# A change to a kernel

A Trainium2 kernel in raw Bass. Each change is traced through the code before it is run; then its result is given, and at the end why.

## The inputs

From the reference program:

~~~python
kernel_name = 'mk_seq_preln_d1_jaxref_r8_23dd58'
~~~

The reference program's inputs, by name, type and shape:

~~~text
L0_attn_hidden: float32 [8, 512, 128]
L0_attn_w_norm_in: float32 [128]
L0_attn_w_in_proj: float32 [128, 1544]
L0_attn_conv_w: float32 [256, 1, 4]
L0_attn_conv_b: float32 [256]
L0_attn_w_dt: float32 [8, 256]
L0_attn_b_dt: float32 [256]
L0_attn_A_log: float32 [8]
L0_attn_D: float32 [8]
L0_attn_w_norm_out: float32 [256]
L0_attn_w_out_proj: float32 [256, 128]
L0_ffn_gate_w: float32 [128, 4]
L0_ffn_gate_b: float32 [4]
L0_ffn_sw1: float32 [2, 128, 512]
L0_ffn_sb1: float32 [2, 512]
L0_ffn_sw2: float32 [2, 512, 128]
L0_ffn_sb2: float32 [2, 128]
L0_ffn_rw1: float32 [4, 128, 512]
L0_ffn_rb1: float32 [4, 512]
L0_ffn_rw2: float32 [4, 512, 128]
L0_ffn_rb2: float32 [4, 128]
~~~

## The kernel

This version passes the check below. Parts that the changes do not touch are left out, as marked.

~~~python
from contextlib import ExitStack
import numpy as np
import concourse.bass as bass
from concourse import mybir
ALU = mybir.AluOpType
ACT = mybir.ActivationFunctionType
AX_X = mybir.AxisListType.X
F32 = mybir.dt.float32
F32R = mybir.dt.float32r
BF16 = mybir.dt.bfloat16
P = 128
NCH = 4
SEQ = NCH * P
DI = 256
NB = DI // P
NH = 8
NP = NH // 2
HD = DI // NH
NS = 64
NG = 6
NE = 4
NF = 4
NBLK = NG * NF
TAPS = 4
RING = 3
LAG = 2
CHUNKS_FROM = 12
LATE = 4
LN_EPS = 1e-5
RMS_EPS = float(np.finfo(np.float32).eps)
CLAMP = 30.0
MASKED = -1e30
Z0, DT0, X0, B0, C0, WCOLS = 0, 256, 512, 768, 1280, 1792
def nth(s, per, k):
    if isinstance(s, int) and s * per + k <= 0:
        return None
    return s * per + k
def is_seq(s, n):
    return isinstance(s, int) and s == n
def build(nc, a, out):
# ... lines 41 to 43 left out
    with ExitStack() as ctx:
        def sb(name, shape, dt=F32):
            return ctx.enter_context(nc.sbuf_tensor(name, shape, dt))
        def sem(name):
            return ctx.enter_context(nc.semaphore(name))
        bank = [ctx.enter_context(nc.psum_tensor(f"bank{i}", [P, 512], F32)) for i in range(8)]
        HID = bank[0:2]
        FOUT = bank[2]
        TR = bank[3]
        MAIN = bank[4:8]
        TR_BF = TR[:, 0:256].bitcast(BF16)
# ... lines 55 to 66 left out
        BT = sb("BT", [P, NP, SEQ])
        CT = sb("CT", [P, NP, SEQ])
# ... lines 69 to 75 left out
        b2r = cols[:, 26:30]
        conv_b = cols[:, 30:32]
        wn_in = cols[:, 32:33]
        wn_out = cols[:, 33:35]
        b2sh = sb("b2sh", [P, 1])
        b2sum = sb("b2sum", [P, 1])
        conv_w = sb("conv_w", [P, NB, TAPS])
        w_dt = sb("w_dt", [NH, DI])
        wdtT = sb("wdtT", [NH, P])
# ... lines 85 to 98 left out
        def late_part(n):
            used[0] += n
            return late[:, used[0] - n:used[0]]
        w1h = sb("w1h", [P, NG, 512], F32R)
        w1l = sb("w1l", [P, NG, 512], F32R)
        w2h = sb("w2h", [P, NG, NF, P], F32R)
        w2l = sb("w2l", [P, NG, NF, P], F32R)
        x_in = sb("x_in", [P, NCH, P])
        st1 = sb("st1", [P, NCH, 6])
        mv1 = sb("mv1", [P, NCH, 2])
        v1 = sb("v1", [P, 2, NCH])
        rs1 = sb("rs1", [P, 2, NCH])
        one_rs = sb("one_rs", [P, NCH])
        mean_rs = sb("mean_rs", [P, NCH])
        hn = sb("hn", [P, NCH, P])
        xr = sb("xr", [P, NCH, P])
        hTh = sb("hTh", [P, SEQ], F32R)
        hTl = sb("hTl", [P, SEQ], F32R)
        xpad = sb("xpad", [P, NB, TAPS - 1 + SEQ])
        cv = sb("cv", [P, NB, SEQ])
        xs = sb("xs", [P, NCH, DI])
        sz = sb("sz", [P, NCH, DI])
        dtv = sb("dtv", [P, NCH, DI])
        sp = sb("sp", [P, NCH, DI])
        dsum = sb("dsum", [P, NCH * NH])
        dta = sb("dta", [P, NCH * NH])
        ecs = sb("ecs", [P, NCH, NH])
        tdx = sb("tdx", [P, NCH, NP])
        rem1 = sb("rem1", [P, NCH, NH])
        rem2 = sb("rem2", [P, NCH, NH])
        lparts = sb("lparts", [P, NCH, 3, NH], BF16)
        lT = sb("lT", [3 * NH, SEQ], BF16)
        btok = sb("btok", [P, NP * P])
        decay = sb("decay", [P, 2, NP, P])
        mg = sb("mg", [P, 2, NP, P])
        xw = sb("xw", [P, NP, 2, HD])
        xd = sb("xd", [P, DI])
        state = sb("state", [P, NP, 2 * HD])
# ... lines 137 to 142 left out
        rstd = sb("rstd", [P, NCH])
        yT = sb("yT", [P, NB, SEQ])
        x1 = late_part(NCH * P).rearrange("p (c d) -> p c d", c=NCH)
        st2 = sb("st2", [P, NCH, 6])
# ... lines 147 to 150 left out
        fn = late_part(NCH * P).rearrange("p (c d) -> p c d", c=NCH)
        fTh = sb("fTh", [P, SEQ], F32R)
        fTl = sb("fTl", [P, SEQ], F32R)
        lg = sb("lg", [P, NCH, NE])
        gmax = sb("gmax", [P, NCH])
# ... lines 156 to 164 left out
        gparts = sb("gparts", [P, NCH, 3, NE], BF16)
        gT = sb("gT", [3 * NE, SEQ], BF16)
        wbc = late_part(NE * SEQ).rearrange("p (e t) -> p e t", e=NE)
        act_f = late_part(RING * SEQ).rearrange("p (r t) -> p r t", r=RING)
        act_h = sb("act_h", [P, RING, SEQ], F32R)
        act_l = sb("act_l", [P, RING, SEQ], F32R)
        acc = late_part(SEQ)
        term = late_part(SEQ)
        out_t = late_part(NCH * P).rearrange("p (c d) -> p c d", c=NCH)
        def f(ap):
            return ap.bitcast(F32)
# ... lines 176 to 182 left out
        ln1_mv = sem("ln1_mv")
        ln1_v = sem("ln1_v")
        ln1_rs = sem("ln1_rs")
        hn_ready = sem("hn_ready")
        hnT_psum = sem("hnT_psum")
        hTh_ready = sem("hTh_ready")
        hTl_ready = sem("hTl_ready")
        xr_scales = sem("xr_scales")
        xr_ready = sem("xr_ready")
        proj_psum = sem("proj_psum")
        xpad_ready = sem("xpad_ready")
        sz_ready = sem("sz_ready")
        dtv_ready = sem("dtv_ready")
        b_ready = sem("b_ready")
        c_ready = sem("c_ready")
        c2_ready = sem("c2_ready")
        conv_step = sem("conv_step")
        xtok_psum = sem("xtok_psum")
        xs_ready = sem("xs_ready")
        dt_clamped = sem("dt_clamped")
        dt_exp = sem("dt_exp")
        dt_log = sem("dt_log")
        dt_steps = sem("dt_steps")
        lcs_psum = sem("lcs_psum")
        ecs_ready = sem("ecs_ready")
        lpart_steps = sem("lpart_steps")
        lT_psum = sem("lT_psum")
        lT_ready = sem("lT_ready")
        seg_psum = sem("seg_psum")
        decay_ready = sem("decay_ready")
        btok_psum = sem("btok_psum")
        btok_ready = sem("btok_ready")
        g_psum = sem("g_psum")
        mg_ready = sem("mg_ready")
        xw_ready = sem("xw_ready")
# ... lines 218 to 236 left out
        fT_psum = sem("fT_psum")
        fTh_ready = sem("fTh_ready")
# ... lines 239 to 248 left out
        hid_psum = sem("hid_psum")
# ... lines 250 to 269 left out
        def block_at(i, prev, older):
            q, b = (older, NBLK - LATE + i) if i < LATE else (prev, i - LATE)
            return None if q is None or i < 0 else (q, b)
        def at(k):
            return slice(k * P, (k + 1) * P)
        @block.sync
        def _(sp_eng):
            src = [a["sb1"].rearrange("n (b p) -> (n b) p", p=P), a["rb1"].rearrange("n (b p) -> (n b) p", p=P),
                   a["sb2"], a["rb2"], a["conv_b"].rearrange("(b p) -> b p", p=P),
                   a["w_norm_in"].rearrange("(b p) -> b p", p=P), a["w_norm_out"].rearrange("(b p) -> b p", p=P)]
            sp_eng.dma_start(x_in[:], x_dram[0]).then_inc(x_loaded, 16)
# ... lines 281 to 290 left out
            sp_eng.dma_start(gw[:], a["gate_w"]).then_inc(small_in, 16)
            sp_eng.dma_start(conv_w[:], a["conv_w"].rearrange("(b p) one k -> p b (one k)", p=P)).then_inc(small_in, 16)
            sp_eng.dma_start(w_out_raw[:], a["w_out_proj"].rearrange("(b p) o -> p b o", p=P)).then_inc(small_in, 16)
            sp_eng.dma_start(wf_raw[:, 0, 0:2, :], a["sw1"].rearrange("n d f -> d n f")).then_inc(wf_in, 16)
# ... lines 295 to 299 left out
            def body(s, prev, older):
                if s is not None and not is_seq(s, n_seq - 1):
                    sp_eng.wait_ge(xr_ready, nth(s, 4, 4))
                    sp_eng.dma_start(x_in[:], x_dram[s + 1]).then_inc(x_loaded, 16)
                if older is not None:
                    sp_eng.wait_ge(out_ready, nth(older, 1, 1))
                    sp_eng.dma_start(out_dram[older], out_t).then_inc(out_stored, 16)
# ... lines 307 to 309 left out
        def _(pe):
            mm = nc.tensor.matmul
            def split(dst, stat_h, stat_l, mov_h, mov_l):
                mm(dst, stat_h, mov_l, start=True, stop=False)
                mm(dst, stat_l, mov_h, start=False, stop=False)
                return mm(dst, stat_h, mov_h, start=False, stop=True)
            def hn_transposes(s):
                if (v := nth(s, 4, -1)) is not None:
                    pe.wait_ge(yT_ready, v)
                for c in range(NCH):
                    pe.wait_ge(hn_ready, nth(s, 4, c + 1))
                    ins = nc.tensor.transpose(TR[:, at(c)], hn[:, c, :], ident[:])
                ins.then_inc(hnT_psum, 1)
            def proj(s, j):
                dst = MAIN[j % 4]
                pe.wait_ge(hTl_ready, nth(s, 1, 1))
                if is_seq(s, 0) and j in (0, 2):
                    pe.wait_ge(weights_set, 1 + j // 2)
                if j == 0 and (v := nth(s, 4, 0)) is not None:
                    pe.wait_ge(yz_ready, v)
                if j == 1 and (v := nth(s, 8, 0)) is not None:
                    pe.wait_ge(decay_ready, v)
                if j == 2 and (v := nth(s, 4, 0)) is not None:
                    pe.wait_ge(x1_ready, v)
                if j in (4, 5):
                    pe.wait_ge(xpad_ready, nth(s, 2, j - 3))
                if j in (6, 7, 8, 9):
                    pe.wait_ge(dtv_ready, nth(s, 4, j - 5))
                if j >= 10:
                    dst = MAIN[j - 10]
                    last, k = ((b_ready, 3), (b_ready, 4), (xs_ready, 1), (xs_ready, 2))[j - 10]
                    pe.wait_ge(last, nth(s, 2 if last is xs_ready else 4, k))
                if j < 2:
                    ins = split(dst[:], wh[:, X0 + j * P:X0 + (j + 1) * P], wl[:, X0 + j * P:X0 + (j + 1) * P], hTh[:], hTl[:])
                elif j < 6:
                    c = j - 2
                    ins = split(dst[:], hTh[:, at(c)], hTl[:, at(c)], wh[:, 0:512], wl[:, 0:512])
                else:
                    k = B0 + (j - 6) * P
                    ins = split(dst[:], wh[:, k:k + P], wl[:, k:k + P], hTh[:], hTl[:])
                ins.then_inc(proj_psum, 1)
            def x_tokens(s, i):
                pe.wait_ge(b_ready, nth(s, 4, i + 1))
                if i == 0:
                    pe.wait_ge(conv_step, nth(s, 8, 8))
                for j in range(2):
                    for b in range(NB):
                        ins = nc.tensor.transpose(MAIN[2 + i][:, at(2 * j + b)], cv[:, b, at(2 * i + j)], ident[:])
                ins.then_inc(xtok_psum, 1)
            def lcs(s, prev, older):
                if older is not None:
                    pe.wait_ge(out_ready, nth(older, 1, 1))
                elif prev is not None:
                    pe.wait_ge(gate_logits, nth(prev, 3, 1))
                if is_seq(s, 0):
                    pe.wait_ge(tables_set, 14)
                pe.wait_ge(dt_steps, nth(s, 3, 3))
                mm(TR[:, 0:32], upto[:], dta[:], start=True, stop=True)
                mm(TR[:, 32:64], ones[:], dta[:], start=True, stop=True).then_inc(lcs_psum, 1)
            def l_transposes(s):
                pe.wait_ge(ecs_ready, nth(s, 3, 3))
                pe.wait_ge(lpart_steps, nth(s, 5, 5))
                for c in range(NCH):
                    ins = nc.tensor.transpose(TR_BF[0:3 * NH, at(c)], lparts[:, c, :, :].rearrange("p a h -> p (a h)"), ident_bf[:])
                ins.then_inc(lT_psum, 1)
# ... lines 375 to 442 left out
            def out_projection(s):
                pe.wait_ge(mg_ready, nth(s, 8, 8))
                pe.wait_ge(yT_ready, nth(s, 4, 4))
                for c in range(NCH):
                    for b in range(NB):
                        ins = mm(MAIN[2][:, at(c)], yT[:, b, at(c)], w_out[:, b, :], start=(b == 0), stop=(b == NB - 1))
                ins.then_inc(o_psum, 1)
            def f_transposes(s, prev):
                pe.wait_ge(yT_ready, nth(prev, 4, 4))
                for c in range(NCH):
                    pe.wait_ge(fn_ready, nth(prev, 4, c + 1))
                    ins = nc.tensor.transpose(TR[:, at(c)], fn[:, c, :], ident[:])
                ins.then_inc(fT_psum, 1)
            def gate(prev):
                pe.wait_ge(fTl_ready, nth(prev, 1, 1))
                for c in range(NCH):
                    ins = split(TR[:, c * NE:(c + 1) * NE], fTh[:, at(c)], fTl[:, at(c)], gwh[:], gwl[:])
                ins.then_inc(gate_psum, 1)
# ... lines 461 to 475 left out
            def first(prev, b):
                if is_seq(prev, 0) and b == 0:
                    pe.wait_ge(fl_set, 2)
                g, k = divmod(b, NF)
                if (v := nth(prev, NBLK, b - 1)) is not None:
                    pe.wait_ge(act_ready, v)
                if b == 0:
                    pe.wait_ge(fTl_ready, nth(prev, 1, 1))
                split(HID[b % 2][:], w1h[:, g, at(k)], w1l[:, g, at(k)], fTh[:], fTl[:]).then_inc(hid_psum, 1)
            def second(prev, b):
                g, k = divmod(b, NF)
                begins = b in (0, 8, 12, 16, 20)
                ends = b in (7, 11, 15, 19, 23)
                if b == 0:
                    if (v := nth(prev, 4, 0)) is not None:
                        pe.wait_ge(term_ready, v)
                if b == 8:
                    pe.wait_ge(shared_ready, nth(prev, 1, 1))
                if b in (12, 16, 20):
                    pe.wait_ge(term_ready, nth(prev, 4, b // 4 - 2))
                r = b % RING
                pe.wait_ge(act_l_ready, nth(prev, NBLK, b + 1))
                mm(FOUT[:], w2h[:, g, k, :], act_l[:, r, :], start=begins, stop=False)
                mm(FOUT[:], w2l[:, g, k, :], act_h[:, r, :], start=False, stop=False)
                mm(FOUT[:], w2h[:, g, k, :], act_h[:, r, :], start=False, stop=ends).then_inc(second_done, 1)
            def out_transposes(prev, older):
                if prev is not None:
                    pe.wait_ge(gate_logits, nth(prev, 3, 1))
                else:
                    pe.wait_ge(fTl_ready, nth(older, 1, 1))
                pe.wait_ge(acc_ready, nth(older, 4, 4))
                for c in range(NCH):
                    ins = nc.tensor.transpose(TR[:, at(c)], acc[:, at(c)], ident[:])
                ins.then_inc(outT_psum, 1)
            def scan_part(s, prev, older, i):
                if i == 0:
                    proj(s, 0)
                    proj(s, 1)
                if i == 2:
                    proj(s, 2)
                    proj(s, 3)
                if i == 3:
                    proj(s, 4)
                if i == 4:
                    proj(s, 5)
                    proj(s, 6)
                    proj(s, 7)
                if i in (5, 6):
                    proj(s, i + 3)
                    x_tokens(s, i - 5)
                if i == 7:
                    proj(s, 10)
                    proj(s, 11)
                if i in (8, 9):
                    proj(s, i + 4)
                if i == 9:
                    lcs(s, prev, older)
                if i == 10:
                    l_transposes(s)
                if i >= CHUNKS_FROM:
                    c, step = divmod(i - CHUNKS_FROM, 3)
                    if step == 0:
                        segments(s, c)
                        if c < NCH - 1:
                            b_tokens(s, c)
                    if step == 1:
                        if c > 0:
                            y_transposes(s, c - 1)
                        gram(s, c, prev)
                    if step == 2:
                        if c == NCH - 1 and not is_seq(s, n_seq - 1):
                            hn_transposes(s + 1)
                        y_product(s, c)
            def body(s, prev, older):
                for i in range(NBLK):
                    if prev is not None:
                        if i == 4:
                            f_transposes(s, prev)
                        if i == 5:
                            gate(prev)
                    if s is not None and i != CHUNKS_FROM:
                        scan_part(s, prev, older, i)
                    if prev is not None:
                        if i == 10:
                            g_transposes(s, prev)
                        if i in (11, 12):
                            weight_rows(s, prev, 2 * i - 22)
                            weight_rows(s, prev, 2 * i - 21)
                    if s is not None and i == CHUNKS_FROM:
                        scan_part(s, prev, older, i)
                    if older is not None and i == 7:
                        out_transposes(prev, older)
                    if new := block_at(i, prev, older):
                        first(*new)
                    if old := block_at(i - LAG, prev, older):
                        second(*old)
                if prev is not None:
                    second(prev, NBLK - LATE - 2)
                if s is not None:
                    y_transposes(s, NCH - 1)
                if prev is not None:
                    second(prev, NBLK - LATE - 1)
                if s is not None:
                    out_projection(s)
            pe.wait_ge(tables_set, 1)
            pe.wait_ge(rows_in, 7 * 16)
            nc.tensor.transpose(MAIN[0][:, 0:35], rows[:], ident[0:35, 0:35]).then_inc(cols_psum, 1)
            hn_transposes(0)
            pe.wait_ge(w_scaled, 1)
            nc.tensor.transpose(MAIN[1][0:NH, 0:P], w_raw[:, 1536:1544], ident[:]).then_inc(wdtT_psum, 1)
            pe.wait_ge(wdtT_set, 1)
            pe.wait_ge(wdt_in, 16)
# ... lines 588 to 590 left out
        def _(act):
            nc.scalar.preload_act_table_set("natural_log_exp_and_others")
            def ffn_high(k):
                if k == 0:
                    act.wait_ge(wf_in, 4 * 16)
                    nc.scalar.copy(w1h[:], wf_raw[:, 0]).then_inc(fh_set, 1)
                else:
                    nc.scalar.copy(w2h[:].rearrange("p n b o -> p (n b o)"), wf_raw[:, 1].rearrange("p n f -> p (n f)"))\
                        .then_inc(fh_set, 1)
            def hT(s):
                act.wait_ge(hnT_psum, nth(s, 1, 1))
                nc.scalar.copy(hTh[:], TR[:]).then_inc(hTh_ready, 1)
            def x_copy(s, b):
                act.wait_ge(proj_psum, nth(s, 14, b + 1))
                nc.scalar.copy(xpad[:, b, TAPS - 1:], MAIN[b][:]).then_inc(xpad_ready, 1)
            def fT(prev):
                act.wait_ge(fT_psum, nth(prev, 1, 1))
                nc.scalar.copy(fTh[:], TR[:]).then_inc(fTh_ready, 1)
            def silu_z(s, c):
                act.wait_ge(proj_psum, nth(s, 14, c + 3))
                nc.scalar.activation(sz[:, c, :], MAIN[(c + 2) % 4][:, 0:DI], ACT.Silu).then_inc(sz_ready, 1)
            def b_copy(s, b):
                act.wait_ge(proj_psum, nth(s, 14, b + 7))
                nc.scalar.copy(BT[:, b, :], MAIN[(b + 2) % 4][:]).then_inc(b_ready, 1)
            def c_copy(s, b):
                act.wait_ge(proj_psum, nth(s, 14, b + 11))
                nc.scalar.copy(CT[:, b, :], MAIN[b][:]).then_inc(c2_ready, 1)
            def silu_x(s, i):
                act.wait_ge(xtok_psum, nth(s, 2, i + 1))
                nc.scalar.activation(xs[:, 2 * i:2 * i + 2, :].rearrange("p c d -> p (c d)"), MAIN[2 + i][:], ACT.Silu)\
                    .then_inc(xs_ready, 1)
            def softplus(s):
                act.wait_ge(dt_clamped, nth(s, 1, 1))
                nc.scalar.activation(sp[:], sp[:], ACT.Exp).then_inc(dt_exp, 1)
                act.wait_ge(dt_exp, nth(s, 1, 1))
                nc.scalar.activation(sp[:], sp[:], ACT.Ln, bias=1.0).then_inc(dt_log, 1)
            def gate_exps(prev):
                act.wait_ge(gate_logits, nth(prev, 3, 3))
                nc.scalar.activation(gexp[:], lg[:], ACT.Exp).then_inc(gate_exp, 1)
            def chunk_decays(s):
                act.wait_ge(lcs_psum, nth(s, 1, 1))
                nc.scalar.activation(ecs[:].rearrange("p c h -> p (c h)"), TR[:, 0:32], ACT.Exp).then_inc(ecs_ready, 1)
                tot = TR[:, 32:64].rearrange("p (c n t) -> p c n t", n=NP, t=2)
                for t in range(2):
                    q = slice(64 * t, 64 * t + 64)
                    nc.scalar.activation(tdx[q, :, :], tot[q, :, :, t], ACT.Exp).then_inc(ecs_ready, 1)
            def weight_copy(prev, e):
                act.wait_ge(wbc_psum, nth(prev, 4, e + 1))
                nc.scalar.copy(wbc[:, e, :], MAIN[3 - e % 2][:]).then_inc(wbc_ready, 1)
# ... lines 640 to 647 left out
            def keep_x1(prev, older):
                if older is not None:
                    act.wait_ge(out_ready, nth(older, 1, 1))
                act.wait_ge(x1_ready, nth(prev, 4, 4))
                nc.scalar.copy(x1_kept[:], x1).then_inc(x1_kept_ready, 1)
            def shared_out(prev):
                act.wait_ge(second_done, nth(prev, NBLK, 8))
                if (v := nth(prev, 1, 0)) is not None:
                    act.wait_ge(outT_psum, v)
                nc.scalar.activation(acc, FOUT[:], ACT.Identity, bias=b2sum[:], scale=0.5).then_inc(shared_ready, 1)
# ... lines 658 to 669 left out
            def y_out(s, c):
                act.wait_ge(yz_ready, nth(s, 4, c + 1))
                nc.scalar.activation(junk[:], yz[:], ACT.Square, accum_out=ssq[:, c:c + 1]).then_inc(ssq_ready, 1)
                act.wait_ge(yT_psum, nth(s, 4, c + 1))
                nc.scalar.copy(yT[:, :, at(c)], TR[:, 0:DI].rearrange("p (b t) -> p b t", t=P)).then_inc(yT_ready, 1)
            def scan_part(s, i):
                if i == 0:
                    x_copy(s, 0)
                    x_copy(s, 1)
                if i == 2:
                    nc.scalar.preload_act_table_set("silu_and_others")
                    silu_z(s, 0)
                    silu_z(s, 1)
                if i in (3, 4):
                    silu_z(s, i - 1)
                if i == 4:
                    b_copy(s, 0)
                    b_copy(s, 1)
                if i in (5, 6):
                    b_copy(s, i - 3)
                    silu_x(s, i - 5)
                if i in (8, 9):
                    c_copy(s, i - 6)
                if i == 9:
                    if is_seq(s, 0):
                        ffn_high(0)
                    chunk_decays(s)
                if i >= CHUNKS_FROM:
                    c, step = divmod(i - CHUNKS_FROM, 3)
                    if step == 0:
                        decays(s, c)
                    if step == 1 and c > 0:
                        y_out(s, c - 1)
                    if step == 2 and c == NCH - 1 and not is_seq(s, n_seq - 1):
                        hT(s + 1)
            def body(s, prev, older):
                for i in range(NBLK):
                    if prev is not None and i == 4:
                        fT(prev)
                    if prev is not None and i in (11, 12):
                        weight_copy(prev, 2 * i - 22)
                        weight_copy(prev, 2 * i - 21)
                    if s is not None:
                        scan_part(s, i)
                    if is_seq(s, 0) and i == 14:
                        ffn_high(1)
                    if prev is not None and i == 9:
                        keep_x1(prev, older)
                    if new := block_at(i, prev, older):
                        relu(*new)
                    if s is not None and i == 6:
                        nc.scalar.preload_act_table_set("natural_log_exp_and_others")
                    if prev is not None and i == 6:
                        gate_exps(prev)
                    if s is not None and i == 6:
                        softplus(s)
                    if prev is not None and i == 7 + LATE + LAG:
                        shared_out(prev)
                if s is not None:
                    y_out(s, NCH - 1)
# ... lines 730 to 743 left out
        def _(dve):
            v_ = nc.vector
            def split_small():
                dve.wait_ge(a_set, 1)
                v_.tensor_scalar(a_neg[:], a_exp[:], -1.0 / HD, None, ALU.mult).then_inc(a_set, 1)
                v_.tensor_copy(gwh[:], gw[:]).then_inc(a_set, 1)
                dve.wait_ge(a_set, 3)
                v_.tensor_tensor(gwl[:], gw[:], f(gwh[:]), ALU.subtract).then_inc(a_set, 1)
                for b in range(NB):
                    v_.tensor_scalar(w_out[:, b, :], w_out_raw[:, b, :], wn_out[:, b:b + 1], None, ALU.mult).then_inc(a_set, 1)
                dve.wait_ge(a_set, 6)
            def norm1(s):
# ... lines 756 to 762 left out
                dve.wait_ge(ln1_mv, nth(s, 4, 4))
                v_.tensor_scalar(v1[:, 0, :], mv1[:, :, 1], LN_EPS, None, ALU.add).then_inc(ln1_v, 1)
                v_.tensor_scalar(v1[:, 1, :], mv1[:, :, 1], 1.0 + RMS_EPS, LN_EPS * RMS_EPS, ALU.mult, ALU.add).then_inc(ln1_v, 1)
            def norm1_apply(s):
                dve.wait_ge(ln1_rs, nth(s, 1, 1))
                if (v := nth(s, 1, 0)) is not None:
                    dve.wait_ge(hnT_psum, v)
                for c in range(NCH):
                    v_.tensor_scalar(hn[:, c, :], x_in[:, c, :], mv1[:, c, 0:1], rs1[:, 1, c:c + 1], ALU.subtract, ALU.mult)\
                        .then_inc(hn_ready, 1)
            def residual(s):
                v_.tensor_scalar(one_rs[:], rs1[:, 0, :], 1.0, None, ALU.add).then_inc(xr_scales, 1)
                v_.tensor_tensor(mean_rs[:], mv1[:, :, 0], rs1[:, 0, :], ALU.mult).then_inc(xr_scales, 1)
                dve.wait_ge(xr_scales, nth(s, 2, 2))
                for c in range(NCH):
                    v_.tensor_scalar(xr[:, c, :], x_in[:, c, :], one_rs[:, c:c + 1], mean_rs[:, c:c + 1], ALU.mult, ALU.subtract)\
                        .then_inc(xr_ready, 1)
            def hT_low(s):
                dve.wait_ge(hTh_ready, nth(s, 1, 1))
                v_.tensor_tensor(hTl[:], TR[:], f(hTh[:]), ALU.subtract).then_inc(hTl_ready, 1)
            def conv(s, b):
                dve.wait_ge(xpad_ready, nth(s, 2, b + 1))
                v_.tensor_scalar(cv[:, b, :], xpad[:, b, 0:SEQ], conv_w[:, b, 0:1], conv_b[:, b:b + 1], ALU.mult, ALU.add)\
                    .then_inc(conv_step, 1)
                for k in range(1, TAPS):
                    dve.wait_ge(conv_step, nth(s, 8, 4 * b + k))
                    v_.scalar_tensor_tensor(cv[:, b, :], xpad[:, b, k:k + SEQ], conv_w[:, b, k:k + 1], cv[:, b, :],
                                            ALU.mult, ALU.add).then_inc(conv_step, 1)
            def dt_add(s, c):
                dve.wait_ge(sz_ready, nth(s, 4, c + 1))
                v_.tensor_tensor(dtv[:, c, :], MAIN[(c + 2) % 4][:, DI:2 * DI], b_dt[:], ALU.add).then_inc(dtv_ready, 1)
            def dt_clamp(s):
                dve.wait_ge(dtv_ready, nth(s, 4, 4))
                v_.tensor_scalar(sp[:], dtv[:], CLAMP, None, ALU.min).then_inc(dt_clamped, 1)
            def dt_decay(s):
                dve.wait_ge(dt_log, nth(s, 1, 1))
                v_.tensor_tensor(dtv[:], dtv[:], sp[:], ALU.max).then_inc(dt_steps, 1)
                dve.wait_ge(dt_steps, nth(s, 3, 1))
                v_.tensor_reduce(dsum[:], dtv[:].rearrange("p c (h d) -> p (c h) d", d=HD), AX_X, ALU.add).then_inc(dt_steps, 1)
                dve.wait_ge(dt_steps, nth(s, 3, 2))
                v_.tensor_tensor(dta[:].rearrange("p (c h) -> p c h", h=NH), dsum[:].rearrange("p (c h) -> p c h", h=NH),
                                 a_neg[:].unsqueeze(1).to_broadcast([P, NCH, NH]), ALU.mult).then_inc(dt_steps, 1)
            def three_parts(src, parts, r1, r2, steps, s, per, first):
                v_.tensor_copy(parts[:, :, 0, :], src).then_inc(steps, 1)
# ... lines 807 to 814 left out
            def l_parts(s):
                dve.wait_ge(ecs_ready, nth(s, 3, 3))
                three_parts(TR[:, 0:32].rearrange("p (c h) -> p c h", h=NH), lparts, rem1, rem2, lpart_steps, s, 5, 0)
            def lT_copy(s):
                dve.wait_ge(lT_psum, nth(s, 1, 1))
                v_.tensor_copy(lT[:], TR_BF[0:3 * NH, :]).then_inc(lT_ready, 1)
            def c_copy(s, b):
                dve.wait_ge(proj_psum, nth(s, 14, b + 11))
                v_.tensor_copy(CT[:, b, :], MAIN[b][:]).then_inc(c_ready, 1)
            def attend(s, c, step):
                if step == 1:
                    for hf in range(2):
                        dve.wait_ge(g_psum, nth(s, 8, 2 * c + hf + 1))
                        dve.wait_ge(decay_ready, nth(s, 8, 2 * c + hf + 1))
                        if hf == 0 and (v := nth(s, 4, c)) is not None:
                            dve.wait_ge(y_psum, v)
                        v_.tensor_tensor(mg[:, hf, :, :].rearrange("p n l -> p (n l)"), MAIN[2 + hf][:],
                                         decay[:, hf, :, :].rearrange("p n l -> p (n l)"), ALU.mult).then_inc(mg_ready, 1)
                if step == 2:
                    dve.wait_ge(y_psum, nth(s, 4, c + 1))
                    dve.wait_ge(xd_ready, nth(s, 4, c + 1))
                    if c == 0:
                        v_.tensor_tensor(yt[:], MAIN[0][:, 0:DI], xd[:], ALU.add).then_inc(y_steps, 1)
                        dve.wait_ge(y_steps, nth(s, 10, 1))
                    else:
                        first = 3 * c - 2
                        v_.tensor_tensor(yt[:].rearrange("p (h d) -> p h d", h=NH),
                                         MAIN[0][:, DI:2 * DI].rearrange("p (h d) -> p h d", h=NH),
                                         ecs[:, c, :].unsqueeze(2).to_broadcast([P, NH, HD]), ALU.mult).then_inc(y_steps, 1)
                        dve.wait_ge(y_steps, nth(s, 10, first + 1))
                        v_.tensor_tensor(yt[:], MAIN[0][:, 0:DI], yt[:], ALU.add).then_inc(y_steps, 1)
                        dve.wait_ge(y_steps, nth(s, 10, first + 2))
                        v_.tensor_tensor(yt[:], yt[:], xd[:], ALU.add).then_inc(y_steps, 1)
                        dve.wait_ge(y_steps, nth(s, 10, first + 3))
                    if (v := nth(s, 4, c)) is not None:
                        dve.wait_ge(ssq_ready, v)
                        dve.wait_ge(yT_psum, v)
                    v_.tensor_tensor(yz[:], yt[:], sz[:, c, :], ALU.mult).then_inc(yz_ready, 1)
                    if c < NCH - 1:
                        first = (0, 2, 5)[c]
                        if c > 0:
                            v_.tensor_tensor(state_m[:], state[:], tdx[:, c, :].unsqueeze(2).to_broadcast([P, NP, 2 * HD]),
                                             ALU.mult).then_inc(state_step, 1)
                            dve.wait_ge(state_step, nth(s, 8, first + 1))
                            first += 1
                        dve.wait_ge(s_psum, nth(s, 3, c + 1))
                        if (v := nth(s, 4, c + 1 if c > 0 else 0)) is not None:
                            dve.wait_ge(y_psum, v)
                        own = MAIN[1][:, 0:256].rearrange("p (n d) -> p n d", n=NP)
                        for t in range(2):
                            q, d = slice(64 * t, 64 * t + 64), slice(HD * t, HD * t + HD)
                            if c == 0:
                                v_.tensor_copy(state[q, :, d], own[q, :, d]).then_inc(state_step, 1)
                            else:
                                v_.tensor_tensor(state[q, :, d], own[q, :, d], state_m[q, :, d], ALU.add).then_inc(state_step, 1)
                        dve.wait_ge(state_step, nth(s, 8, first + 2))
            def mean_square(s):
                dve.wait_ge(ssq_ready, nth(s, 4, 4))
                v_.tensor_scalar(msq[:], ssq[:], 1.0 / DI, RMS_EPS, ALU.mult, ALU.add).then_inc(msq_ready, 1)
            def add_residual(prev):
                if is_seq(prev, 0):
# ... lines 876 to 880 left out
                for c in range(NCH):
                    v_.scalar_tensor_tensor(x1[:, c, :], MAIN[2][:, at(c)], rstd[:, c:c + 1], xr[:, c, :], ALU.mult, ALU.add)\
                        .then_inc(x1_ready, 1)
            def norm2(prev):
# ... lines 885 to 891 left out
                dve.wait_ge(ln2_mv, nth(prev, 4, 4))
                v_.tensor_scalar(v2[:], mv2[:, :, 1], LN_EPS, None, ALU.add).then_inc(ln2_v, 1)
            def norm2_apply(prev):
                dve.wait_ge(ln2_rs, nth(prev, 1, 1))
                for c in range(NCH):
                    v_.tensor_scalar(fn[:, c, :], x1[:, c, :], mv2[:, c, 0:1], rs2[:, c:c + 1], ALU.subtract, ALU.mult)\
                        .then_inc(fn_ready, 1)
            def fT_low(prev):
                dve.wait_ge(fTh_ready, nth(prev, 1, 1))
                v_.tensor_tensor(fTl[:], TR[:], f(fTh[:]), ALU.subtract).then_inc(fTl_ready, 1)
            def logits(prev):
                dve.wait_ge(gate_psum, nth(prev, 1, 1))
                v_.tensor_tensor(lg[:], TR[:, 0:NCH * NE].rearrange("p (c e) -> p c e", e=NE),
                                 gb[:].unsqueeze(1).to_broadcast([P, NCH, NE]), ALU.add).then_inc(gate_logits, 1)
                dve.wait_ge(gate_logits, nth(prev, 3, 1))
                v_.tensor_reduce(gmax[:], lg[:], AX_X, ALU.max).then_inc(gate_logits, 1)
                dve.wait_ge(gate_logits, nth(prev, 3, 2))
                v_.tensor_tensor(lg[:], lg[:], gmax[:].unsqueeze(2).to_broadcast([P, NCH, NE]), ALU.subtract).then_inc(gate_logits, 1)
            def top_two(prev):
                def step(k):
                    dve.wait_ge(gate_steps, nth(prev, 13, k))
                dve.wait_ge(gate_exp, nth(prev, 1, 1))
                v_.tensor_reduce(gsum[:], gexp[:], AX_X, ALU.add).then_inc(gate_steps, 1)
                step(1)
                v_.reciprocal(gsum[:], gsum[:]).then_inc(gate_steps, 1)
                step(2)
                v_.tensor_tensor(gw_n[:], gexp[:], gsum[:].unsqueeze(2).to_broadcast([P, NCH, NE]), ALU.mult).then_inc(gate_steps, 1)
                step(3)
                mine = gw_n[:].unsqueeze(3).to_broadcast([P, NCH, NE, NE])
                other = gw_n[:].unsqueeze(2).to_broadcast([P, NCH, NE, NE])
                v_.tensor_tensor(above[:], mine, other, ALU.is_lt).then_inc(gate_steps, 1)
                v_.tensor_tensor(level[:], mine, other, ALU.is_le).then_inc(gate_steps, 1)
                step(5)
                v_.tensor_tensor(level[:].rearrange("p c e j -> p c (e j)"), level[:].rearrange("p c e j -> p c (e j)"),
                                 lower[:].rearrange("p e j -> p (e j)").unsqueeze(1).to_broadcast([P, NCH, NE * NE]),
                                 ALU.mult).then_inc(gate_steps, 1)
                step(6)
                v_.tensor_tensor(above[:], above[:], level[:], ALU.max).then_inc(gate_steps, 1)
                step(7)
                v_.tensor_reduce(rank[:], above[:].rearrange("p c e j -> p (c e) j"), AX_X, ALU.add).then_inc(gate_steps, 1)
                step(8)
                v_.scalar_tensor_tensor(kept[:].rearrange("p c e -> p (c e)"), rank[:], 1.5, gw_n[:].rearrange("p c e -> p (c e)"),
                                        ALU.is_lt, ALU.mult).then_inc(gate_kept, 1)
                dve.wait_ge(gate_kept, nth(prev, 1, 1))
                three_parts(kept[:], gparts, grem1, grem2, gate_steps, prev, 13, 8)
            def gT_copy(prev):
                dve.wait_ge(gT_psum, nth(prev, 1, 1))
                v_.tensor_copy(gT[:], B2_BF[0:3 * NE, :]).then_inc(gT_ready, 1)
            def act_low(prev, b):
                r = b % RING
                dve.wait_ge(act_ready, nth(prev, NBLK, b + 1))
                v_.tensor_tensor(act_l[:, r, :], act_f[:, r, :], f(act_h[:, r, :]), ALU.subtract).then_inc(act_l_ready, 1)
            def routed_out(prev, e):
                dve.wait_ge(second_done, nth(prev, NBLK, 12 + 4 * e))
                dve.wait_ge(wbc_ready, nth(prev, 4, 4))
                if (v := nth(prev, 4, e)) is not None:
                    dve.wait_ge(acc_ready, v)
                v_.scalar_tensor_tensor(term, FOUT[:], b2r[:, e:e + 1], wbc[:, e, :], ALU.add, ALU.mult).then_inc(term_ready, 1)
            def store(prev):
                dve.wait_ge(x1_kept_ready, nth(prev, 1, 1))
                dve.wait_ge(outT_psum, nth(prev, 1, 1))
                if (v := nth(prev, 16, 0)) is not None:
                    dve.wait_ge(out_stored, v)
                v_.tensor_tensor(out_t.rearrange("p c d -> p (c d)"), TR[:], x1_kept[:].rearrange("p c d -> p (c d)"), ALU.add)\
                    .then_inc(out_ready, 1)
            def scan_part(s, i):
                last = is_seq(s, n_seq - 1)
                if i == 1:
                    conv(s, 0)
                if i == 2:
                    dt_add(s, 0)
                    dt_add(s, 1)
                if i == 3:
                    dt_add(s, 2)
                if i == 4:
                    dt_add(s, 3)
                    dt_clamp(s)
                if i == 7:
                    c_copy(s, 0)
                    c_copy(s, 1)
                if i == 8:
                    dt_decay(s)
                if i == 9:
                    l_parts(s)
                if i == 10:
                    lT_copy(s)
                    residual(s)
                if i >= CHUNKS_FROM:
                    attend(s, *divmod(i - CHUNKS_FROM, 3))
                if i == 15 and not last:
                    norm1(s + 1)
                if i == 18 and not last:
                    norm1_apply(s + 1)
            def body(s, prev, older):
                for i in range(NBLK):
                    if prev is not None:
                        if i == 1:
                            norm2_apply(prev)
                        if i == 4:
                            fT_low(prev)
                    if s is not None:
                        scan_part(s, i)
                    if prev is not None:
                        if i == 0:
                            add_residual(prev)
                            norm2(prev)
                        if i == 5:
                            logits(prev)
                        if i == 7:
                            top_two(prev)
                        if i == 10:
                            gT_copy(prev)
                    if is_seq(s, 0) and i == 3:
                        split_small()
                    if older is not None and i == 7:
                        store(older)
                    if new := block_at(i, prev, older):
                        act_low(*new)
                    if s is not None:
                        if i == 2:
                            conv(s, 1)
                        if i == NBLK - 1 and not is_seq(s, n_seq - 1):
                            hT_low(s + 1)
                    if older is not None and i == 3 + LAG:
                        routed_out(older, 3)
                    if prev is not None and i in (15 + LAG, 19 + LAG):
                        routed_out(prev, (i - 15 - LAG) // 4)
                if s is not None:
                    mean_square(s)
                if prev is not None:
                    routed_out(prev, 2)
            norm1(0)
            dve.wait_ge(cols_set, 1)
            dve.wait_ge(win_in, 16)
            v_.tensor_scalar(w_raw, w_raw, wn_in, None, ALU.mult).then_inc(w_scaled, 1)
            norm1_apply(0)
            dve.wait_ge(w_scaled, 1)
            v_.tensor_copy(wh[:, X0:], w_raw[:, 256:1536]).then_inc(wh_set, 1)
# ... lines 1030 to 1041 left out
        def _(pool):
            g = nc.gpsimd
            def ffn_low(k):
                pool.wait_ge(fh_set, k + 1)
                if k == 0:
                    g.tensor_tensor(w1l[:], wf_raw[:, 0], f(w1h[:]), ALU.subtract).then_inc(fl_set, 1)
# ... lines 1048 to 1050 left out
            def rsqrt1(s):
                pool.wait_ge(ln1_v, nth(s, 2, 2))
                g.tensor_tensor(rs1[:].rearrange("p a c -> p (a c)"), v1[:].rearrange("p a c -> p (a c)"), half[:], ALU.pow)\
                    .then_inc(ln1_rs, 1)
            for t, v in ((ident, 0.0), (half, -0.5), (state, 0.0)):
                g.memset(t[:], v).then_inc(zeros_set, 1)
            g.memset(xpad[:, :, 0:TAPS - 1], 0.0).then_inc(zeros_set, 1)
            pool.wait_ge(zeros_set, 4)
            g.affine_select(out=ident[:], in_=ident[:], pattern=[[-1, P]], compare_op=ALU.not_equal, fill=1.0, base=0,
                            channel_multiplier=1).then_inc(tables_set, 1)
            rsqrt1(0)
            for t, v in ((ident_bf, 0.0), (ones, 1.0), (upto, 1.0), (mask, 0.0), (pick_head, 0.0),
                         (minus_head, 0.0), (pick_expert, 0.0), (lower, 1.0)):
                g.memset(t[:], v).then_inc(zeros_set, 1)
            pool.wait_ge(zeros_set, 12)
            g.affine_select(out=ident_bf[:], in_=ident_bf[:], pattern=[[-1, P]], compare_op=ALU.not_equal, fill=1.0, base=0,
                            channel_multiplier=1).then_inc(tables_set, 1)
            g.affine_select(out=upto[:], in_=upto[:], pattern=[[1, P]], compare_op=ALU.is_ge, fill=0.0, base=0,
                            channel_multiplier=-1).then_inc(tables_set, 1)
            g.affine_select(out=mask[:], in_=mask[:], pattern=[[0, NP], [1, P]], compare_op=ALU.is_ge, fill=MASKED, base=0,
                            channel_multiplier=-1).then_inc(tables_set, 1)
            g.affine_select(out=lower[:], in_=lower[:], pattern=[[1, NE], [-1, NE]], compare_op=ALU.is_gt, fill=0.0, base=0,
                            channel_multiplier=0).then_inc(tables_set, 1)
            k = 5
            for t, n, v in ((pick_head, NH, 1.0), (minus_head, NH, -1.0), (pick_expert, NE, 1.0)):
                for part in range(3):
                    g.affine_select(out=t[:], in_=t[:], pattern=[[-1, n], [0, P]], compare_op=ALU.not_equal, fill=v,
                                    base=-part * n, channel_multiplier=1).then_inc(tables_set, 1)
                    k += 1
                    pool.wait_ge(tables_set, k)
            def rsqrt2(prev):
                pool.wait_ge(ln2_v, nth(prev, 1, 1))
                g.tensor_tensor(rs2[:], v2[:], half[:, 0:NCH], ALU.pow).then_inc(ln2_rs, 1)
            def rsqrt_y(s):
                pool.wait_ge(msq_ready, nth(s, 1, 1))
                g.tensor_tensor(rstd[:], msq[:], half[:, 0:NCH], ALU.pow).then_inc(rstd_ready, 1)
            def skip(s, c):
                if c == 0:
                    pool.wait_ge(xs_ready, nth(s, 2, 2))
                if (v := nth(s, 4, c)) is not None:
                    pool.wait_ge(yz_ready, v)
                g.tensor_tensor(xd[:].rearrange("p (h d) -> p h d", h=NH), xs[:, c, :].rearrange("p (h d) -> p h d", h=NH),
                                d_bc[:].unsqueeze(2).to_broadcast([P, NH, HD]), ALU.mult).then_inc(xd_ready, 1)
            def weigh(s, c):
                for hf in range(2):
                    pool.wait_ge(decay_ready, nth(s, 8, 2 * c + hf + 1))
                    if hf == 0 and (v := nth(s, 3, c)) is not None:
                        pool.wait_ge(s_psum, v)
                    g.tensor_tensor(xw[:, :, hf, :], xs[:, c, :].rearrange("p (n t d) -> p n t d", n=NP, t=2)[:, :, hf, :],
                                    decay[:, hf, :, P - 1:P].to_broadcast([P, NP, HD]), ALU.mult).then_inc(xw_ready, 1)
            def add_term(prev, e):
                pool.wait_ge(term_ready, nth(prev, 4, e + 1))
                if e == 0:
                    pool.wait_ge(shared_ready, nth(prev, 1, 1))
                else:
                    pool.wait_ge(acc_ready, nth(prev, 4, e))
                g.tensor_tensor(acc, acc, term, ALU.add).then_inc(acc_ready, 1)
            def body(s, prev, older):
                last = is_seq(s, n_seq - 1)
                if prev is not None:
                    rsqrt2(prev)
                if older is not None:
                    add_term(older, 3)
                if is_seq(s, 0):
                    ffn_low(0)
                for i in range(CHUNKS_FROM, NBLK):
                    c, step = divmod(i - CHUNKS_FROM, 3)
                    if is_seq(s, 0) and i == CHUNKS_FROM + 4:
                        ffn_low(1)
                    if s is not None and step == 0:
                        skip(s, c)
                        if c < NCH - 1:
                            weigh(s, c)
                    if s is not None and i == 16 and not last:
                        rsqrt1(s + 1)
                    if prev is not None and i in (15 + LAG, 19 + LAG):
                        add_term(prev, (i - 15 - LAG) // 4)
                if prev is not None:
                    add_term(prev, 2)
                if s is not None:
                    rsqrt_y(s)
            bodies(pool, body)
_INS = ["hidden", "w_norm_in", "w_in_proj", "conv_w", "conv_b", "w_dt", "b_dt", "A_log", "D", "w_norm_out", "w_out_proj"]
_FFN = ["gate_w", "gate_b", "sw1", "sb1", "sw2", "sb2", "rw1", "rb1", "rw2", "rb2"]
def kernel(**inputs):
# ... lines 1136 to 1140 left out
    for name in ["L0_attn_" + n for n in _INS] + ["L0_ffn_" + n for n in _FFN]:
        v = np.ascontiguousarray(inputs[name])
        arrays[name + "_dram"] = v
        args[name.split("_", 2)[2]] = nc.dram_tensor(name + "_dram", v.shape, _mybir.dt.from_np(v.dtype), kind="ExternalInput").ap()
    out = nc.dram_tensor("out_dram", inputs["L0_attn_hidden"].shape, _mybir.dt.float32, kind="ExternalOutput").ap()
# ... lines 1146 to 1149 left out
~~~

## The check

Each version is built for the chip and then run in the instruction-level simulator with its race detector on. The run must end, and the outputs must be finite and agree with the reference within bounds. A version can fail by a data race, a semaphore race, a deadlock, NaN or inf, wrong values, a read of memory that it has not written, or a refusal by the build. The simulator fills memory that was never written with NaN and refuses most reads of bytes that still belong to an earlier tile. The race detector takes semaphore waits and drains, with what follows from them, as order. Queue order serves between TensorE's matmuls and transposes, except in the row-tile case below; on another engine it does not order a compute instruction's write after an earlier compute instruction's read, whatever the distance. It also counts as data races, when nothing orders them, two engines on one PSUM bank and 32-partition quadrant, reads included; two matmuls from different row tiles of one tiling mode into one bank and quadrant; and two Pool instructions in which different Q7 cores both read or both write the same 16 partitions, the cores being counted from each operand's start partition. A wait on an engine's compute instruction covers its earlier compute instructions. Most reads of SBUF or PSUM bytes last written under another tensor's name are refused, padding included.

## Change 1, to the kernel above

~~~diff
--- before.py
+++ after.py
@@ -528,9 +528,9 @@
                     proj(s, 11)
                 if i in (8, 9):
                     proj(s, i + 4)
-                if i == 9:
+                if i == 10:
                     lcs(s, prev, older)
-                if i == 10:
+                if i == 11:
                     l_transposes(s)
                 if i >= CHUNKS_FROM:
                     c, step = divmod(i - CHUNKS_FROM, 3)
@@ -549,7 +549,7 @@
             def body(s, prev, older):
                 for i in range(NBLK):
                     if prev is not None:
-                        if i == 4:
+                        if i == 3:
                             f_transposes(s, prev)
                         if i == 5:
                             gate(prev)
@@ -690,7 +690,7 @@
                     silu_x(s, i - 5)
                 if i in (8, 9):
                     c_copy(s, i - 6)
-                if i == 9:
+                if i == 10:
                     if is_seq(s, 0):
                         ffn_high(0)
                     chunk_decays(s)
@@ -704,7 +704,7 @@
                         hT(s + 1)
             def body(s, prev, older):
                 for i in range(NBLK):
-                    if prev is not None and i == 4:
+                    if prev is not None and i == 3:
                         fT(prev)
                     if prev is not None and i in (11, 12):
                         weight_copy(prev, 2 * i - 22)
@@ -971,11 +971,11 @@
                     c_copy(s, 1)
                 if i == 8:
                     dt_decay(s)
-                if i == 9:
+                if i == 10:
                     l_parts(s)
-                if i == 10:
+                    residual(s)
+                if i == 11:
                     lT_copy(s)
-                    residual(s)
                 if i >= CHUNKS_FROM:
                     attend(s, *divmod(i - CHUNKS_FROM, 3))
                 if i == 15 and not last:
@@ -987,7 +987,7 @@
                     if prev is not None:
                         if i == 1:
                             norm2_apply(prev)
-                        if i == 4:
+                        if i == 3:
                             fT_low(prev)
                     if s is not None:
                         scan_part(s, i)
~~~

### Trace

1. Hunks in order.
 - PE `scan_part`: `lcs` moves from i=9 to 10 and `l_transposes` from 10 to 11. Bank TR; semaphores lcs_psum, lT_psum.
 - PE `body`: `f_transposes` moves from i=4 to 3. TR, fT_psum.
 - ACT `scan_part`: `ffn_high(0)` and `chunk_decays` move from 9 to 10. w1h, ecs, tdx; fh_set, ecs_ready.
 - ACT `body`: `fT` moves from 4 to 3. Writes fTh; fTh_ready.
 - DVE `scan_part`: `l_parts` moves from 9 to 10, `residual` stays in 10 but now follows `l_parts`, `lT_copy` moves from 10 to 11. lparts, xr, lT.
 - DVE `body`: `fT_low` moves from 4 to 3. Writes fTl; fTl_ready.

2. lcs chain, s=1. PE i=10 `lcs` waits dt_steps 6, met by DVE i=8. ACT `chunk_decays` waits lcs_psum 2; DVE `l_parts` waits ecs_ready 6; PE i=11 `l_transposes` waits ecs_ready 6 and lpart_steps 10; DVE `lT_copy` waits lT_psum 2. Every producer stands in the same or an earlier slot, ahead of its consumer. PE now runs `g_transposes` between `lcs` and `l_transposes`; its lines are left out, so its waits are not judged. The printed part of this chain has no cycle.

3. Does TR clash in the lcs chain? `lcs` waits `out_ready` for older, or `gate_logits` otherwise, so the store or logits read is over. `l_transposes` overwrites TR[:, 0:256] only after ecs_ready (ACT reads done) and lpart_steps (DVE read done). Ordered.

4. `residual(s)` before `lT_copy`: it reads x_in, mv1, rs1 and writes xr. The reload of x_in waits `xr_ready, nth(s, 4, 4)`, which still follows all four reads. xr was last read by `add_residual(prev)` at i=0, whose x1_ready increments precede PE's `proj(s, 2)` wait; DVE at i=2 waits sz_ready, downstream of that projection. That closes the write after read.

5. `ffn_high(0)` at i=10 in sequence 0: wf_in 64 does not depend on the slot, and `ffn_high(1)` at i=14 still comes second, so fh_set counts 1, then 2. Pool's `ffn_low(0)` merely waits longer.

6. `f_transposes(prev)` at PE i=3: which earlier data sits in TR? `pe.wait_ge(yT_ready, nth(prev, 4, 4))` covers the last y copy, and `hTl_ready` was awaited in `proj(s, 0)`. fn_ready comes from `norm2_apply` at DVE i=1. ACT `fT` and DVE `fT_low` at i=3 then find their producers. No cycle in the printed lines, and TR is free.

7. What else uses fTh and fTl around i=3? `first(q, b)` has `split(HID[b % 2][:], w1h..., w1l..., fTh[:], fTl[:])`. By `block_at`, with LATE=4 and NBLK=24, slots i=0,1,2,3 give (older, 20), (older, 21), (older, 22), (older, 23); i=4 gives (prev, 0). So slot 3 still reads the fTh/fTl of older.

8. Order within PE's slot 3: `f_transposes(s, prev)` is at the top, then `scan_part` with proj(s, 4), then `first(older, 23)`. Take s=2, prev=1, older=0: the transposes raise fT_psum to 2 before block 23's three matmuls are issued.

9. Does anything hold `fT(prev)` back? Its only wait is `act.wait_ge(fT_psum, nth(prev, 1, 1))`, i.e. 2. ACT's earlier work at i=2 is silu_z and relu(older, 22), whose hid_psum is at most block 22's. `nc.scalar.copy(fTh[:], TR[:])` may thus start while PE is in proj(s, 4) or in block 23. Nothing orders it after block 23's reads of fTh.

10. Could `first(older, 23)` be finished anyway? It waits `act_ready` at nth(0, 24, 22)=22, a relu already past, which says nothing to ACT about PE's later reads. In the old slot 4, the transposes followed block 23 on PE, where matmuls complete in order, so fT_psum covered its reads. The move removes that cover.

11. fTl likewise: `fT_low` waits only `fTh_ready`, and `v_.tensor_tensor(fTl[:], TR[:], ...)` races block 23's moving operand. In slot 3, `first` waits on fTl_ready only for b == 0. Block 23 is therefore likely to read sequence prev's activations and give wrong expert output as well, but the unordered accesses are met first.

12. Does the case arise? It needs a body with both prev and older. `bodies` is left out, but the `nth(older…)` waits and `out_transposes(prev, older)` show a pipeline of three sequences, so two or more sequences reach it.

13. Forecast: a data race on fTh between ACT's copy in `fT(prev)` and PE's `first(older, 23)`, with its twin on fTl from DVE, present on every schedule because no wait orders the pair. Wrong values rank behind it. A deadlock through the unseen `g_transposes` has no printed support.

Verdict before the run: it fails with a data race (chance of passing: 3 in 100).

### Result

The version failed with a data race.

~~~text
RaceCondition: Single-core race (core 0)
WRITE(fTh) without proper synchronization with prior op READ(fTh) which is PE instruction #633, but this WRITE is only synchronized with PE instructions through #627.
Prior Instruction I-997 :  PE Matmult out=[dt.float32@bank1_set:[[512, 128], [1, 512]]] in=[dt.float32r@fTh_set:[[512, 128], [1, 512]], dt.float32r@w1h_set+2944:[[3072, 128], [1, 128]]] start_tensor_calc=False stop_tensor_calc=True tile_size=(128, 128) tile_position=(0, 0)  update:S[hid_psum]++1
Current Instruction I-3318 : ACT TensorCopy wait:S[fT_psum]>=2 out=[dt.float32r@fTh_set:[[512, 128], [1, 512]]] in=[dt.float32@bank3_set:[[512, 128], [1, 512]]]  update:S[fTh_ready]++1
~~~

## Trying a fix

Steps 7 to 10 found it. Offset 2944 in `w1h` is block 23, read at PE #633; `fT_psum` at 2 covers only #627, the last transpose, six matmuls earlier. The repair must put `f_transposes` behind `first(older, 23)`; moving it within slot 3 covers `fTl` too.

~~~diff
--- before.py
+++ after.py
@@ -550,6 +550,4 @@
                 for i in range(NBLK):
                     if prev is not None:
-                        if i == 3:
-                            f_transposes(s, prev)
                         if i == 5:
                             gate(prev)
@@ -568,4 +566,6 @@
                     if new := block_at(i, prev, older):
                         first(*new)
+                    if prev is not None and i == 3:
+                        f_transposes(s, prev)
                     if old := block_at(i - LAG, prev, older):
                         second(*old)
~~~

PE now issues block 23 first, so `fT_psum` covers its reads, and `fTh_ready` carries that on to `fT_low`. Block 23 waits for the relu of block 22, which ACT issues in slot 2, ahead of `fT`, so no cycle appears. No count changes. The remaining risk is a fault in the moved `lcs` chain, likely small, where left-out `g_transposes` and `segments` lines could rely on the old order. Chance of passing: 88 in 100.

The patched version passed the check.

The run confirms the reordering: the patch cures the race, on `fTl` as well, though it was not run on a chip. "must" is too strong, since a wait in `fT` for block 23's `hid_psum` would also do. "covers only #627" should read through #627. The forecast's "relu of block 22" is false: `nth(prev, NBLK, b - 1)` gives 22, block 21's relu. Given up is the chance for the copies in `fT` and `fT_low` to run beside `proj(s, 4)` and block 23; the transposes themselves share PE's queue with those matmuls. No run tested the moved `lcs` chain alone.

## Why change 1 failed

A wait on an engine's compute instruction covers its earlier compute instructions, as the check's text says, not its later ones. In the passing kernel the transposes came at i=4, after block 23, and the Trainium skill's TensorE page says that matmuls complete in program order, so the semaphore raised by the transposes also covered that block's reads.

A chip would be exposed too: engines run in parallel, and block 23 could multiply the next sequence's activations (not run).

The trace in hindsight. The forecast before the run was right, by the true cause. Steps 7 to 10 decided it, and they hold.

Step 3 is false in "or `gate_logits` otherwise": the code has `elif prev is not None`, so at s=0 `lcs` waits for neither. There `hTl_ready`, awaited in `proj(s, 0)`, covers the earlier TR reads.

The result settles what step 12 inferred without `bodies`: a body with prev=1 and older=0 exists. The `fTl` twin of step 11 is sound in the code, though the message does not name it. Step 2 left `g_transposes` open; the patched version keeps its place after `lcs` and passes, so no fault showed there, though its waits remain unread.

To carry over. When a producer in a software-pipelined kernel moves earlier, list which older blocks still read the overwritten buffer from that point on, and check that some wait, direct or through a chain of waits, orders the overwrite after those reads.
